# A change to a kernel

A Trainium2 kernel in raw Bass. Each change is traced through the code before it is run; then its result is given, and at the end why.

## The inputs

From the reference program:

~~~python
kernel_name = 'mk_perceiver_d1_seqx_r4_7cbc0b'
~~~

The reference program's inputs, by name, type and shape:

~~~text
x: float32 [32, 32, 256]
ctx_768: float32 [32, 257, 192]
mask_BxS2_bf1: bool [32, 257]
L0_xattn_Wq: float32 [256, 256]
L0_xattn_Wk: float32 [192, 256]
L0_xattn_Wv: float32 [192, 256]
L0_xattn_Wo: float32 [256, 256]
L0_attn_w_qkvff: float32 [1280, 256]
L0_attn_w_gated: float32 [256, 256]
L0_attn_b_gated: float32 [256]
L0_attn_w_proj: float32 [256, 256]
L0_attn_b_proj: float32 [256]
L0_attn_gn_w: float32 [256]
L0_attn_gn_b: float32 [256]
L0_attn_w_ff: float32 [256, 512]
L0_attn_rms_w: float32 [256]
L0_ffn_W1: float32 [1024, 256]
L0_ffn_b1: float32 [1024]
L0_ffn_W2: float32 [256, 1024]
L0_ffn_b2: float32 [256]
~~~

## The kernel

This version passes the check below. Parts that the changes do not touch are left out, as marked.

~~~python
from contextlib import ExitStack
import numpy as np
import concourse.bass as bass
from concourse import mybir
F32, F16, BF16, U8 = mybir.dt.float32, mybir.dt.float16, mybir.dt.bfloat16, mybir.dt.uint8
ALU = mybir.AluOpType
ACT = mybir.ActivationFunctionType
AX_X = mybir.AxisListType.X
B, S, C = 32, 32, 256
M, CC = 257, 192
H, HD = 16, 16
G, A = 4, 4
MF = 256
TB = 4
T = B // TB
P = 128
KR = CC - P
FF = 1024
BIG = 2.0 ** 126
HUGE = 3.0e38
EPS = 1e-5
SLOTS = 5
PASSED = {}
PE_PLAN = {0: [("T2", 2)], 2: [("O2", 3)], 4: [("ST", 2)], 5: [("Y", 2)], 6: [("XT", -1)], 7: [("Q", -1)],
           8: [("OT", 1)], 9: [("WO", 1), ("YT", 2)], 11: [("ACC", 2)], 12: [("T", 1)], 14: [("QK", 1)],
           15: [("G", 1)], 16: [("FF", 1), ("T3", 2)], 17: [("VR", 1)], 18: [("Ha", 2)], 19: [("Hb", 2)]}
ACT_PLAN = {6: [("y_squares", 2), ("XT", -1)], 7: [("Q", -1)], 10: [("squares_sum", 1)],
            12: [("T", 1)], 16: [("G", 1), ("T3", 2)], 17: [("VR", 1), ("FF", 1)], 18: [("Ha", 2)],
            19: [("Hb", 2)]}
DVE_PLAN = {0: [("Hb", 3), ("T2", 2)], 3: [("O2", 3), ("q_stats", -1)], 4: [("ST", 2)], 5: [("q_norm", -1), ("Y", 2)],
            6: [("y_variance", 2)], 7: [("Q", -1)], 8: [("OT", 1), ("y_norm", 2)], 9: [("WO", 1), ("YT", 2)], 10: [("norm", 1)],
            11: [("rms_norm", 1), ("ACC", 2)], 12: [("T", 1), ("ffn_norm", 2)],
            14: [("QK", 1)], 15: [("G", 1)], 16: [("T3", 2)], 17: [("gate", 1)], 19: [("Ha", 2)]}
POOL_PLAN = {0: [("low_b", 3), ("r_queries", 2)], 4: [("q_norm", -1)], 6: [("y_rstd", 2)],
             9: [("norm", 1)], 11: [("nrm", 1), ("ffn_norm", 2)], 12: [("out_bias", 2), ("residual", 1)],
             15: [("qk_sum", 1)], 17: [("gates", 1)], 18: [("v_blocks", 1)], 19: [("low_a", 2)]}
JOBS = {0: {3 + i: ("qkvff", i) for i in range(6)} | {9: ("gated", 0), 12: ("means", 0)},
        1: {0: ("w1", 0), 1: ("w1", 1), 2: ("w2", 0), 3: ("w2", 1), 4: ("wff", 0), 10: ("proj", 0)}}
ORDER = [(step, slot) for step in JOBS for slot in JOBS[step]]
JOB_COUNT = {place: number for number, place in enumerate(ORDER)}
TERNARY = {13: (0, 0), 14: (0, 1), 16: (1, 0), 17: (1, 1)}
FIRST_STEP = {15: "XT", 16: "Q"}
def job_of(t, slot, inside):
    if not inside and (t, slot) in JOB_COUNT:
        return JOB_COUNT[t, slot], *JOBS[t][slot]
    return None
def placed(t, b, later, inside):
    tile, place = t + (b + later) // TB, (b + later) % TB
    return (tile, place) if inside or 0 <= tile < T else None
def due(plan, slot, t, inside):
    first = not inside and t == 0
    if first and FIRST_STEP.get(slot) in [name for stages in plan.values() for name, _ in stages]:
        yield FIRST_STEP[slot], 1
    for name, lag in plan.get(slot, []):
        if first and name in FIRST_STEP.values():
            continue
        if inside or 0 <= t - lag < T:
            yield name, t - lag
def run_steps(engine, step):
    for t in range(3):
        step(t)
    with engine.Fori(3, T - 1) as t:
        step(t, True)
    for t in range(T - 1, T + 3):
        step(t)
def need(engine, semaphore, value):
    if isinstance(value, int) and value <= 0:
        return
    engine.wait_ge(semaphore, value)
def apart(engine, *waits):
    waits = [w for w in waits if not (isinstance(w[1], int) and w[1] <= 0)]
    for semaphore, value in waits:
        engine.wait_ge(semaphore, value)
    if any(not isinstance(value, int) for _, value in waits):
        engine.sem_inc(PASSED[engine], 1)
def block_kernel(nc, d, out, vl_dram, mask_dram):
    with ExitStack() as ctx:
        def sb(name, shape, dt=F32):
            return ctx.enter_context(nc.sbuf_tensor(name, shape, dt))
        def ps(name, shape):
            return ctx.enter_context(nc.psum_tensor(name, shape, F32))
        sems = {}
        def sem(name):
            if name not in sems:
                sems[name] = ctx.enter_context(nc.semaphore(name))
            return sems[name]
        ident = sb("ident", [P, P])
        ident16 = sb("ident16", [P, P], F16)
        ones = sb("ones", [P, P])
        halves = sb("halves", [P, 2, G * TB])
        cos_t = sb("cos_t", [P, 2 * C])
        sin_t = sb("sin_t", [P, 2 * C])
        decay = sb("decay", [P, 2, 2 * P])
        head_mask = sb("head_mask", [P, A])
        batch_mask = sb("batch_mask", [P, TB])
        wq = sb("wq", [P, 2, C])
        wkv32 = sb("wkv32", [P, 4, C])
        wkv_hi = sb("wkv_hi", [P, 4, C], F16)
        wkv_lo = sb("wkv_lo", [P, 4, C], F16)
        wo = sb("wo", [P, 2, C])
        qkvff_n = sb("qkvff_n", [P, 10, C])
        gated_n = sb("gated_n", [P, 2, C])
        proj_n = sb("proj_n", [P, 2, C])
        ff_n = sb("ff_n", [P, 2, 2 * C])
        w1_n = sb("w1_n", [P, 8, C])
        w2_n = sb("w2_n", [P, 2, FF])
        rms = sb("rms", [P, 2])
        b_gate = sb("b_gate", [P, 2])
        gn_w = sb("gn_w", [P, 2])
        gn_b = sb("gn_b", [P, 2])
        gn_w2 = sb("gn_w2", [P, 2])
        gn_b2 = sb("gn_b2", [P, 2])
        b1 = sb("b1", [P, 8])
        b_proj = sb("b_proj", [P, C])
        b2 = sb("b2", [P, C])
        qkvff_hi = sb("qkvff_hi", [P, 2, 5 * C], F16)
        qkvff_lo = sb("qkvff_lo", [P, 2, 5 * C], F16)
        gated_hi = sb("gated_hi", [P, 2, C], F16)
        gated_lo = sb("gated_lo", [P, 2, C], F16)
        wff = sb("wff", [P, 4, C])
        wproj = sb("wproj", [P, 2, C])
        w1_t = sb("w1_t", [P, 8, C], F16)
        w2_t = sb("w2_t", [P, 2, FF], F16)
        below = sb("below", [P, 2 * FF], F16)
        scratch = sb("scratch", [P, 2 * FF])
        w1 = sb("w1", [P, 2, FF], F16)
        w2 = sb("w2", [P, 8, C], F16)
        abs_sum = sb("abs_sum", [P, 2])
        mean_abs = sb("mean_abs", [P, 2])
        thr_up = sb("thr_up", [P, 2])
        thr_down = sb("thr_down", [P, 2])
        last_n = sb("last_n", [B, CC])
        last_t = sb("last_t", [P, 2, B])
        kl_hi = sb("kl_hi", [P, 2, B], F16)
        kl_lo = sb("kl_lo", [P, 2, B], F16)
        v_last = sb("v_last", [B, C])
        vl = sb("vl", [P, B, 64])
        xq = sb("xq", [P, C])
        q_stats = sb("q_stats", [P, 6])
        q_mv = sb("q_mv", [P, 2])
        q_ve = sb("q_ve", [P, 1])
        q_rstd = sb("q_rstd", [P, 1])
        xnq = sb("xnq", [P, C])
        xq_t = sb("xq_t", [P, 2, P])
        q_hi = sb("q_hi", [P, 2, P], F16)
        q_lo = sb("q_lo", [P, 2, P], F16)
        qbd_hi = sb("qbd_hi", [P, 2, TB, A, S], F16)
        qbd_lo = sb("qbd_lo", [P, 2, TB, A, S], F16)
        ctx_s = sb("ctx_s", [P, TB, 2, CC + KR])
        mask_u8 = sb("mask_u8", [B, M], U8)
        mask_all = sb("mask_all", [B, M], BF16)
        mask_b = sb("mask_b", [P, TB, M], BF16)
        c_hi = sb("c_hi", [P, 2, 4, P], F16)
        c_lo = sb("c_lo", [P, 2, 2, P], F16)
        k_hi = sb("k_hi", [P, 2, 2, M], F16)
        k_lo = sb("k_lo", [P, 2, 2, M], F16)
        v_s = sb("v_s", [P, TB, 2, G, 2, 64], F16)
        sm = sb("sm", [P, G, M])
        neg_max = sb("neg_max", [P, G])
        prob = sb("prob", [P, 2, G, M])
        sums = sb("sums", [P, TB, G])
        p_hi = sb("p_hi", [P, 2, 4, P], F16)
        p_lo = sb("p_lo", [P, 2, 4, P], F16)
        rsum = sb("rsum", [P, 2, G])
        last_pv = sb("last_pv", [P, TB, G, HD])
        o_raw = sb("o_raw", [P, 2, G, HD])
        o_sum = sb("o_sum", [P, 2, G, HD])
        o_c = sb("o_c", [P, TB, 64])
        o_t = sb("o_t", [P, 2, TB, S])
        xr = sb("xr", [P, C])
        x1 = sb("x1", [P, C])
        stats = sb("stats", [P, 6])
        mv = sb("mv", [P, 2])
        var_eps = sb("var_eps", [P, 1])
        rstd = sb("rstd", [P, 1])
        xn = sb("xn", [P, C])
        squares = sb("squares", [P, C])
        sum_sq = sb("sum_sq", [P, 1])
        nrm = sb("nrm", [P, 1])
        nrm_c = sb("nrm_c", [P, 1])
        rnrm = sb("rnrm", [P, 1])
        xu = sb("xu", [P, C])
        x_hi = sb("x_hi", [P, 4, P], F16)
        x_lo = sb("x_lo", [P, 4, P], F16)
        gate_b = sb("gate_b", [P, 2, P])
        gate_th = sb("gate_th", [P, 2, P])
        gate = sb("gate", [P, 2, P])
        gate_w = sb("gate_w", [P, 2, P])
        gate_o = sb("gate_o", [P, 2, P])
        below2 = scratch.bitcast(F16)[:, 0:2 * FF]
        qk_cos, qk_sin = scratch[:, 0:512], scratch[:, 512:1024]
        qk = scratch[:, 1024:1536].rearrange("p (k n) -> p k n", k=4)
        qk_t = scratch[:, 1536:2048].rearrange("p (k n) -> p k n", k=4)
        rbd = w2_n[:, 0, :].rearrange("p (m b a r) -> p m b a r", m=2, b=TB, a=A)
        vr = sb("vr", [P, C])
        vbd = w2_n[:, 1, :].rearrange("p (g b n) -> p g b n", g=G, b=TB)
        ff_g = sb("ff_g", [P, 4, P])
        st = sb("st", [P, 2, 2, P])
        y_sum = sb("y_sum", [P, TB * G])
        y_mean = sb("y_mean", [P, TB * G])
        y_ctr = sb("y_ctr", [P, TB * G, HD])
        y_sq = sb("y_sq", [P, TB * G, HD])
        y_ss = sb("y_ss", [P, TB * G])
        y_ve = sb("y_ve", [P, TB * G])
        y_rstd = sb("y_rstd", [P, TB * G])
        y_n = sb("y_n", [P, TB, G, HD])
        y_g = sb("y_g", [P, 2, TB, S])
        y_t = sb("y_t", [P, 2, TB, S])
        x_res = sb("x_res", [P, C])
        x_resb = sb("x_resb", [P, C])
        x2 = sb("x2", [P, C])
        f_stats = sb("f_stats", [P, 6])
        f_mv = sb("f_mv", [P, 2])
        f_ve = sb("f_ve", [P, 1])
        f_rstd = sb("f_rstd", [P, 1])
        f_xn = sb("f_xn", [P, C])
        f_hi = sb("f_hi", [P, 2, P], F16)
        f_lo = sb("f_lo", [P, 2, P], F16)
        h_g = w1_n[:, 0:4, :].rearrange("p k (i n) -> p (k i) n", i=2)
        h_hi = w1_t[:, 0:4, :].rearrange("p k (i n) -> p (k i) n", i=2)
        h_lo = w1_t[:, 4:8, :].rearrange("p k (i n) -> p (k i) n", i=2)
        x2b = sb("x2b", [P, C])
        y_out = sb("y_out", [P, C])
        p_ct = ps("p_ct", [P, 512])
# ... lines 225 to 230 left out
        def ax(ap, n):
            return ap.unsqueeze(2).broadcast_to([ap.shape[0], ap.shape[1], n])
        def by_group(w, k):
            return [w[:, k, P * h + 64 * pair:P * h + 64 * pair + 64].rearrange("p (g e) -> p g e", g=G)
                    for pair in range(2) for h in range(2)]
        def load_kv_weights(engine, w, i):
            engine.dma_start(wkv32[:, i, :], d[w][0:P, :]).then_inc(sem(f"{w}_in"), 16)
            engine.dma_start(wkv32[0:64, i + 1, :], d[w][P:CC, :]).then_inc(sem(f"{w}_in"), 16)
            engine.dma_start(wkv32[64:P, i + 1, :], d[w][P:CC, :]).then_inc(sem(f"{w}_in"), 16)
        def bank_of(job):
            return r1 if job % 2 == 1 and job < 12 else r0
        def by_head(w):
            return [w.rearrange("p (g a e) -> p a g e", g=G, a=A)[:, a, :, :] for a in range(A)]
# ... lines 244 to 248 left out
            def load_context(t, b):
                n = 4 * t + b
                need(sp, sem("ct_done"), n - 3)
                src = d["ctx"][bass.ds(n, 1), 0:MF, :].rearrange("o (j p) c -> p (o j) c", p=P)
                sp.dma_start(ctx_s[:, b, :, 0:CC], src).then_inc(sem(f"ctx_in{b}"), 16)
                sp.dma_start(ctx_s[:, b, :, CC:], src[:, :, P:CC]).then_inc(sem(f"ctx_in{b}"), 16)
            def load_mask(t, b):
                n = 4 * t + b
                need(sp, sem("masked"), 4 * (n - 3))
                sp.dma_start(mask_b[:, b, :], mask_dram[bass.ds(n, 1), :].broadcast_to([P, M])
                             ).then_inc(sem(f"mask_in{b}"), 16)
            def load_xq(t):
                need(sp, sem("xnq_ready"), t)
                sp.dma_start(xq[:, :], x_rows[bass.ds(t * P, P), :]).then_inc(sem("xq_in"), 16)
# ... lines 263 to 282 left out
            def load_last_values(first, last, loaded):
                for a in range(A):
                    sp.dma_start(vl[32 * a:32 * a + 32, first:last, :],
                                 vl_dram[first:last, 64 * a:64 * a + 64].unsqueeze(0).broadcast_to([S, last - first, 64])
                                 ).then_inc(sem(loaded), 16)
# ... lines 288 to 337 left out
        def _(pe):
# ... lines 339 to 419 left out
            def heads_transposed(o, rows):
                for b in range(TB):
                    for pair in range(2):
                        half = slice(64 * pair, 64 * pair + 64)
                        last = mm(o[half, 64 * b:64 * b + 64], rows[b], ident[:, half], start=True, stop=True)
                return last
            def OT(u):
                apart(pe, (sem("oc_ready"), 2 * u + 2))
                last = heads_transposed(r1, [o_c[:, b, :] for b in range(TB)])
                last.then_inc(sem("ot_done"), 1)
            def WO(u):
                if isinstance(u, int) and u == 0:
                    pe.wait_ge(sem("wo_in"), 64)
# ... lines 433 to 466 left out
            def Ha(u):
                pe.wait_ge(sem("f_hi_ready"), u + 1)
                pe.wait_ge(sem("f_lo_ready"), u + 1)
                if not (isinstance(u, int) and u + 1 == T):
                    pe.wait_ge(sem("vr_ready"), u + 2)
                hidden(u, r1, 0)
            def Hb(u):
                if not (isinstance(u, int) and u + 1 == T):
                    pe.wait_ge(sem("ff_g_ready"), u + 2)
                hidden(u, r0, 4)
# ... lines 477 to 487 left out
            def three(o, cols):
                for k in range(2):
                    mm(o, x_hi[:, 2 + k, :], qkvff_hi[:, k, cols], start=(k == 0), stop=False)
                    mm(o, x_hi[:, 2 + k, :], qkvff_lo[:, k, cols], start=False, stop=False)
                    last = mm(o, x_lo[:, 2 + k, :], qkvff_hi[:, k, cols], start=False, stop=(k == 1))
                return last
            def QK(u):
                pe.wait_ge(sem("x_hi_ready"), u + 1)
                pe.wait_ge(sem("x_lo_ready"), u + 1)
                three(r1[:, :], slice(0, 2 * C)).then_inc(sem("qk_done"), 1)
# ... lines 498 to 506 left out
            def VR(u):
                pe.wait_ge(sem("qk_taken"), 3 * (u + 1))
                need(pe, sem("f_lo_ready"), u)
                three(r1[:, 0:C], slice(2 * C, 3 * C)).then_inc(sem("vr_done"), 1)
# ... lines 511 to 548 left out
            def Y(u):
# ... lines 550 to 555 left out
                last.then_inc(sem("y_done"), 1)
            def YT(u):
                more = not isinstance(u, int) or u + 3 < T
                apart(pe, (sem("y_n_ready"), u + 1), (sem("q_lo_ready"), u + 4 if more else 0))
                last = heads_transposed(r0, [y_n[:, b, :, :] for b in range(TB)])
                last.then_inc(sem("yt_done"), 1)
            def ACC(u):
                pe.wait_ge(sem("y_t_ready"), u + 1)
                for e in range(4):
# ... lines 565 to 568 left out
            def weights(job, name, part):
# ... lines 570 to 620 left out
                last.then_inc(sem("job_done"), 1)
            stages = {"OT": OT, "WO": WO, "T3": T3, "XT": XT, "Q": Q, "T": TR, "G": GA, "QK": QK, "VR": VR, "Ha": Ha, "Hb": Hb,
                      "O2": O2, "FF": FFN, "T2": T2, "ST": ST, "Y": Y, "YT": YT, "ACC": ACC}
            pe.wait_ge(sem("ident_in"), 16)
            context_transposed(0, 0)
# ... lines 626 to 674 left out
        def _(act):
            def copy(o, i):
                return nc.scalar.activation(o, i, ACT.Copy)
            def context_high(t, b):
                n, par = 4 * t + b, b % 2
                act.wait_ge(sem("ct_done"), n + 1)
                need(act, sem("v_done"), n - 1)
                copy(c_hi[:, par, :, :], p_ct[:, :].rearrange("p (j n) -> p j n", j=4)).then_inc(sem("hi_done"), 1)
            def keys_high(t, b):
                n, par = 4 * t + b, b % 2
                act.wait_ge(sem("k_done"), n + 1)
                need(act, sem("s_done"), 4 * (n - 1))
                copy(k_hi[:, par, :, 0:MF], p_kv[:, :].rearrange("p (m n) -> p m n", m=2)).then_inc(sem("k_hi_ready"), 1)
            def exps(t, b, g):
                n, par = 4 * t + b, b % 2
                act.wait_ge(sem("masked"), 4 * n + g + 1)
                if g == 0:
                    need(act, sem("pt_done"), 2 * (n - 1))
                    need(act, sem("last_pv_ready"), n - 1)
                    if par == 0:
                        need(act, sem("rsum_ready"), 2 * t + b // 2 - 1)
                nc.scalar.activation(prob[:, par, g, :], sm[:, g, :], ACT.Exp, bias=neg_max[:, g:g + 1], scale=-1.0,
                                     accum_out=sums[:, b, g:g + 1]).then_inc(sem("exp_done"), 1)
            def probs_high(t, b, pair):
                n = 4 * t + b
                act.wait_ge(sem("pt_done"), 2 * n + 1 + pair)
                need(act, sem("pv_done"), 2 * n - 1 + pair)
                copy(p_hi[:, pair, :, :], p_pt[:, :].rearrange("p (j n) -> p j n", j=4)
                     ).then_inc(sem(f"p_hi{pair}_ready"), 1)
            def values_high(t, b):
                n = 4 * t + b
                act.wait_ge(sem("v_done"), n + 1)
                need(act, sem("pv_done"), 2 * (n - 3))
                copy(v_s[:, b, :, :, 0, :], p_kv[:, :].rearrange("p (j g n) -> p j g n", j=2, g=G)
                     ).then_inc(sem("v_hi_ready"), 1)
            def XT(u):
                act.wait_ge(sem("xt_done"), u + 1)
                need(act, sem("q_done"), u)
                copy(xq_t[:, :, :], r0[:, 0:C].rearrange("p (k n) -> p k n", k=2)).then_inc(sem("xq_t_ready"), 1)
            def Q(u):
                act.wait_ge(sem("q_done"), u + 1)
                need(act, sem("qbd_ready"), 4 * u)
                copy(q_hi[:, :, :], r0[:, 0:C].rearrange("p (k n) -> p k n", k=2)).then_inc(sem("q_hi_ready"), 1)
            def T3(u):
                act.wait_ge(sem("t3_done"), u + 1)
                need(act, sem("h_done"), 2 * u)
                copy(f_hi[:, :, :], r1[:, 0:C].rearrange("p (k n) -> p k n", k=2)).then_inc(sem("f_hi_ready"), 1)
            def hidden(u, bank, first):
                act.wait_ge(sem("h_done"), 2 * u + 1 + first // 4)
                for m in range(4):
                    nc.scalar.activation(h_g[:, first + m, :], bank[:, P * m:P * m + P], ACT.Gelu,
                                         bias=b1[:, first + m:first + m + 1]).then_inc(sem("h_g_ready"), 1)
            def Ha(u):
                need(act, sem("h_lo_ready"), 2 * u)
                hidden(u, r1, 0)
            def Hb(u):
                hidden(u, r0, 4)
            def squares_sum(u):
                act.wait_ge(sem("xn_ready"), u + 1)
                need(act, sem("nrm_ready"), u)
                nc.scalar.activation(squares[:, :], xn[:, :], ACT.Square,
                                     accum_out=sum_sq[:, :]).then_inc(sem("ss_ready"), 1)
            def TR(u):
                act.wait_ge(sem("tr_done"), u + 1)
                need(act, sem("ff_done"), u)
                copy(x_hi[:, :, :], r0[:, :].rearrange("p (k n) -> p k n", k=4)).then_inc(sem("x_hi_ready"), 1)
            def GA(u):
                act.wait_ge(sem("gate_b_ready"), u + 1)
                need(act, sem("gate_ready"), u)
                nc.scalar.activation(gate_th[:, :, :], gate_b[:, :, :], ACT.Tanh,
                                     scale=0.5).then_inc(sem("gate_th_ready"), 1)
            def VR(u):
                act.wait_ge(sem("vr_done"), u + 1)
                need(act, sem("vbd_ready"), u)
                copy(vr[:, :], r1[:, 0:C]).then_inc(sem("vr_ready"), 1)
            def FFN(u):
                act.wait_ge(sem("ff_done"), u + 1)
                need(act, sem("acc_done"), u)
                nc.scalar.activation(ff_g[:, :, :], r0[:, :].rearrange("p (k n) -> p k n", k=4),
                                     ACT.Gelu).then_inc(sem("ff_g_ready"), 1)
            def y_squares(u):
                act.wait_ge(sem("y_ctr_ready"), u + 1)
                need(act, sem("y_ss_ready"), u)
                nc.scalar.activation(y_sq[:, :, :], y_ctr[:, :, :], ACT.Square).then_inc(sem("y_sq_ready"), 1)
# ... lines 759 to 829 left out
        def _(dve):
# ... lines 831 to 840 left out
            def keys_low(t, b):
                n, par = 4 * t + b, b % 2
                dve.wait_ge(sem("k_hi_ready"), n + 1)
                need(dve, sem("s_done"), 4 * (n - 1))
                v.tensor_tensor(k_lo[:, par, :, 0:MF], p_kv[:, :].rearrange("p (m n) -> p m n", m=2),
                                k_hi[:, par, :, 0:MF], ALU.subtract).then_inc(sem("k_lo_ready"), 1)
            def values_low(t, b):
                n = 4 * t + b
                dve.wait_ge(sem("v_hi_ready"), n + 1)
                need(dve, sem("pv_done"), 2 * (n - 3))
                v.tensor_tensor(v_s[:, b, :, :, 1, :], p_kv[:, :].rearrange("p (j g n) -> p j g n", j=2, g=G),
                                v_s[:, b, :, :, 0, :], ALU.subtract).then_inc(sem("v_lo_ready"), 1)
            def mask_scores(t, b, g):
                n, par, half = 4 * t + b, b % 2, g % 2
                apart(dve, (sem("s_done"), 4 * n + g + 1), (sem(f"mask_in{b}"), 16 * (t + 1)),
                      (sem("exp_done"), 4 * (n - 1) + g + 1))
                v.tensor_tensor_reduce(sm[:, g, :], p_s[half][:, 0:M], mask_b[:, b, :], -(HD ** -0.5), HUGE,
                                       ALU.add, ALU.min, neg_max[:, g:g + 1]).then_inc(sem("masked"), 1)
            def probs_low(t, b, pair):
                n = 4 * t + b
                dve.wait_ge(sem(f"p_hi{pair}_ready"), n + 1)
                need(dve, sem("pv_done"), 2 * n - 1 + pair)
                v.tensor_tensor(p_lo[:, pair, :, :], p_pt[:, :].rearrange("p (j n) -> p j n", j=4),
                                p_hi[:, pair, :, :], ALU.subtract).then_inc(sem(f"p_lo{pair}_ready"), 1)
# ... lines 865 to 868 left out
                    need(dve, sem("oc_ready"), 2 * t + b // 2)
                    v.reciprocal(rsum[:, :, :], sums[:, b - 1:b + 1, :]).then_inc(sem("rsum_ready"), 1)
                dve.wait_ge(sem("pv_done"), 2 * n + 2)
                need(dve, sem("o_summed"), 2 * t + b // 2)
# ... lines 873 to 876 left out
            def statistics(u, x, st_, mv_, stats_sem, mv_sem, used_sem):
                need(dve, used_sem, u)
                v.bn_stats(st_[:, :], x[:, :]).then_inc(stats_sem, 1)
                apart(dve, (stats_sem, u + 1))
                v.bn_aggr(mv_[:, :], st_[:, :]).then_inc(mv_sem, 1)
            def q_stats_(u):
                dve.wait_ge(sem("xq_in"), 16 * (u + 1))
                statistics(u, xq, q_stats, q_mv, sem("q_stats_ready"), sem("q_mv_ready"), sem("xnq_ready"))
            def q_norm(u):
                dve.wait_ge(sem("q_rstd_ready"), u + 1)
                need(dve, sem("xt_done"), u)
                v.tensor_scalar(xnq[:, :], xq[:, :], q_mv[:, 0:1], q_rstd[:, 0:1], ALU.subtract, ALU.mult
                                ).then_inc(sem("xnq_ready"), 1)
            def Q(u):
                dve.wait_ge(sem("q_hi_ready"), u + 1)
                need(dve, sem("qbd_ready"), 4 * u)
                v.tensor_tensor(q_lo[:, :, :], r0[:, 0:C].rearrange("p (k n) -> p k n", k=2), q_hi[:, :, :],
                                ALU.subtract).then_inc(sem("q_lo_ready"), 1)
            def OT(u):
                dve.wait_ge(sem("ot_done"), u + 1)
                need(dve, sem("wo_done"), u)
                v.tensor_copy(o_t[:, :, :, :], r1[:, 0:C].rearrange("p (b h r) -> p h b r", b=TB, h=2)
                              ).then_inc(sem("ot_ready"), 1)
            def WO(u):
                dve.wait_ge(sem("wo_done"), u + 1)
                dve.wait_ge(sem("xr_in"), 16 * (u + 1))
# ... lines 903 to 906 left out
            def T3(u):
                dve.wait_ge(sem("f_hi_ready"), u + 1)
                need(dve, sem("h_done"), 2 * u)
                v.tensor_tensor(f_lo[:, :, :], r1[:, 0:C].rearrange("p (k n) -> p k n", k=2), f_hi[:, :, :],
                                ALU.subtract).then_inc(sem("f_lo_ready"), 1)
            def norm(u):
                dve.wait_ge(sem("rstd_ready"), u + 1)
                need(dve, sem("tr_done"), u)
                need(dve, sem("xres_ready"), 2 * u)
                v.tensor_scalar(xn[:, :], x1[:, :], mv[:, 0:1], rstd[:, 0:1], ALU.subtract, ALU.mult
                                ).then_inc(sem("xn_ready"), 1)
# ... lines 918 to 925 left out
            def high_hidden(u, half):
                dve.wait_ge(sem("h_g_ready"), 8 * u + 4 * half + 4)
                if half == 0:
                    need(dve, sem("o2_done"), u)
                part = slice(4 * half, 4 * half + 4)
                v.tensor_copy(h_hi[:, part, :], h_g[:, part, :]).then_inc(sem("h_hi_ready"), 1)
            def Ha(u):
                high_hidden(u, 0)
            def Hb(u):
                high_hidden(u, 1)
            def TR(u):
                dve.wait_ge(sem("x_hi_ready"), u + 1)
                need(dve, sem("ff_done"), u)
                v.tensor_tensor(x_lo[:, :, :], r0[:, :].rearrange("p (k n) -> p k n", k=4), x_hi[:, :, :],
                                ALU.subtract).then_inc(sem("x_lo_ready"), 1)
            def T2(u):
                dve.wait_ge(sem("t2_done"), u + 1)
                need(dve, sem("st_done"), u)
                need(dve, sem("rbd_ready"), u)
                v.tensor_copy(qk_t[:, :, :], r1[:, :].rearrange("p (k n) -> p k n", k=4)).then_inc(sem("qk_t_ready"), 1)
            def GA(u):
                dve.wait_ge(sem("g_done"), u + 1)
                need(dve, sem("gate_ready"), u)
                v.tensor_tensor(gate_b[:, :, :], r0[:, 0:C].rearrange("p (h n) -> p h n", h=2), ax(b_gate[:, :], P),
                                ALU.add).then_inc(sem("gate_b_ready"), 1)
            def QK(u):
                dve.wait_ge(sem("qk_done"), u + 1)
                need(dve, sem("qk_ready"), u)
                v.tensor_tensor(qk_cos[:, :], r1[:, :], cos_t[:, :], ALU.mult).then_inc(sem("qk_taken"), 1)
                v.tensor_tensor(qk_sin[:, 0::2], r1[:, 1::2], sin_t[:, 0::2], ALU.mult).then_inc(sem("qk_taken"), 1)
                v.tensor_tensor(qk_sin[:, 1::2], r1[:, 0::2], sin_t[:, 1::2], ALU.mult).then_inc(sem("qk_taken"), 1)
            def gate_out(u):
                dve.wait_ge(sem("gate_th_ready"), u + 1)
                need(dve, sem("gate_w_ready"), u)
                need(dve, sem("gate_o_ready"), u)
                v.scalar_tensor_tensor(out=gate[:, :, :], in0=gate_th[:, :, :], scalar=1.0, in1=gate_b[:, :, :],
                                       op0=ALU.add, op1=ALU.mult).then_inc(sem("gate_ready"), 1)
            def O2(u):
                dve.wait_ge(sem("o2_done"), u + 1)
                dve.wait_ge(sem("x2b_ready"), u + 1)
                dve.wait_ge(sem("out_free"), 16 * (u + 1))
                v.tensor_tensor(y_out[:, :], r1[:, 0:C], x2b[:, :], ALU.add).then_inc(sem("y_ready"), 1)
            def ST(u):
                dve.wait_ge(sem("st_done"), u + 1)
                need(dve, sem("y_done"), u)
                for half in range(2):
                    v.tensor_tensor(st[:, half, :, :].rearrange("p m n -> p (m n)"),
                                    p_r[:, 512 * half:512 * half + 256], decay[:, half, :], ALU.mult
                                    ).then_inc(sem("st_ready"), 1)
            def Y(u):
                dve.wait_ge(sem("y_done"), u + 1)
                grouped = r0[:, 0:C].rearrange("p (i n) -> p i n", n=HD)
                v.tensor_reduce(y_sum[:, :], grouped, AX_X, ALU.add).then_inc(sem("y_sum_ready"), 1)
                dve.wait_ge(sem("y_sum_ready"), u + 1)
                v.tensor_scalar(y_mean[:, :], y_sum[:, :], 1.0 / HD, None, ALU.mult).then_inc(sem("y_mean_ready"), 1)
                dve.wait_ge(sem("y_mean_ready"), u + 1)
                need(dve, sem("y_sq_ready"), u)
                v.tensor_tensor(y_ctr[:, :, :], grouped, ax(y_mean[:, :], HD), ALU.subtract
                                ).then_inc(sem("y_ctr_ready"), 1)
            def y_variance(u):
                dve.wait_ge(sem("y_sq_ready"), u + 1)
                need(dve, sem("y_ve_ready"), u)
                v.tensor_reduce(y_ss[:, :], y_sq[:, :, :], AX_X, ALU.add).then_inc(sem("y_ss_ready"), 1)
            def y_norm(u):
                dve.wait_ge(sem("y_rstd_ready"), u + 1)
                need(dve, sem("yt_done"), u)
                v.tensor_tensor(y_n[:, :, :, :].rearrange("p b g n -> p g b n"),
                                y_ctr[:, :, :].rearrange("p (g b) n -> p g b n", g=G),
                                y_rstd[:, :].rearrange("p (g b) -> p g b", g=G).unsqueeze(3).broadcast_to([P, G, TB, HD]),
                                ALU.mult
                                ).then_inc(sem("y_n_ready"), 1)
            def YT(u):
                dve.wait_ge(sem("yt_done"), u + 1)
                dve.wait_ge(sem("gate_w_ready"), u + 1)
                need(dve, sem("acc_done"), u)
                v.tensor_tensor(y_g[:, :, :, :], r0[:, 0:C].rearrange("p (b h r) -> p h b r", b=TB, h=2),
                                gate_w[:, :, :].rearrange("p h (b r) -> p h b r", b=TB), ALU.mult
                                ).then_inc(sem("y_g_ready"), 1)
                dve.wait_ge(sem("y_g_ready"), u + 1)
                dve.wait_ge(sem("gate_o_ready"), u + 1)
                v.tensor_tensor(y_t[:, :, :, :].rearrange("p h b r -> p h (b r)"),
                                y_g[:, :, :, :].rearrange("p h b r -> p h (b r)"), gate_o[:, :, :], ALU.add
                                ).then_inc(sem("y_t_ready"), 1)
            def ACC(u):
                dve.wait_ge(sem("acc_done"), u + 1)
                dve.wait_ge(sem("xres_ready"), 2 * (u + 1))
                need(dve, sem("x2b_ready"), u)
                v.tensor_tensor(x2[:, :], r0[:, 0:C], x_resb[:, :], ALU.add).then_inc(sem("x2_ready"), 1)
                dve.wait_ge(sem("x2_ready"), u + 1)
                statistics(u, x2, f_stats, f_mv, sem("f_stats_ready"), sem("f_mv_ready"), sem("f_xn_ready"))
            def ffn_norm(u):
                dve.wait_ge(sem("f_rstd_ready"), u + 1)
                need(dve, sem("t3_done"), u)
                v.tensor_scalar(f_xn[:, :], x2[:, :], f_mv[:, 0:1], f_rstd[:, 0:1], ALU.subtract, ALU.mult
                                ).then_inc(sem("f_xn_ready"), 1)
            def ternary(i, half):
                w, tern, n = ((w1_n, w1_t, 4), (w2_n, w2_t, 1))[i]
                blocks = slice(n * half, n * half + n)
                cols = slice(FF * half, FF * half + FF)
                flat = w[:, blocks, :].rearrange("p k n -> p (k n)")
                if i == 0:
                    v.tensor_scalar(below[:, cols], flat, thr_down[:, 0:1], None, ALU.is_lt
                                    ).then_inc(sem("below_ready"), 1)
                    dve.wait_ge(sem("below_ready"), half + 1)
                else:
                    dve.wait_ge(sem("below2_ready"), half + 1)
                v.scalar_tensor_tensor(out=tern[:, blocks, :].rearrange("p k n -> p (k n)"), in0=flat,
                                       scalar=thr_up[:, i:i + 1], in1=(below if i == 0 else below2)[:, cols], op0=ALU.is_gt,
                                       op1=ALU.subtract).then_inc(sem("ternary_ready"), 1)
            def weights(job, name, part):
                bank = bank_of(job)
                dve.wait_ge(sem("job_done"), job + 1)
                dve.wait_ge(sem("job_hi"), job + 1)
                if name == "qkvff":
                    k, lot = part // 3, part % 3
                    w = 512 if lot < 2 else 256
                    cols = slice(512 * lot, 512 * lot + w)
                    last = v.scalar_tensor_tensor(out=qkvff_lo[:, k, cols], in0=bank[:, 0:w], scalar=rms[:, k:k + 1],
                                                  in1=qkvff_hi[:, k, cols], op0=ALU.mult, op1=ALU.subtract)
                elif name == "gated":
                    for k in range(2):
                        for o, i, hi in zip(by_group(gated_lo, k), by_head(bank[:, 256 * k:256 * k + 256]),
                                            by_group(gated_hi, k)):
                            last = v.tensor_tensor(o, i, hi, ALU.subtract)
                elif name == "wff":
                    last = v.tensor_copy(wff[:, 2:4, :], r1[:, :].rearrange("p (k n) -> p k n", k=2))
                elif name == "proj":
                    last = v.tensor_copy(wproj[:, 1, :], bank[:, C:2 * C])
                elif name == "w1":
                    last = v.tensor_copy(w1[:, part, 512:1024], bank.bitcast(F16)[:, 512:1024])
                elif name == "w2":
                    last = v.tensor_copy(w2[:, 4 * part + 2:4 * part + 4, :],
                                         bank.bitcast(F16)[:, 512:1024].rearrange("p (k n) -> p k n", k=2))
                else:
                    v.tensor_scalar(mean_abs[:, :], bank[:, 0:2], 1.0 / (FF * C), 1e-8, ALU.mult, ALU.max
                                    ).then_inc(sem("mean_abs_ready"), 1)
                    dve.wait_ge(sem("mean_abs_ready"), 1)
                    v.tensor_scalar(thr_up[:, :], mean_abs[:, :], 0.5, None, ALU.mult).then_inc(sem("thr_ready"), 1)
                    v.tensor_scalar(thr_down[:, :], mean_abs[:, :], -0.5, None, ALU.mult).then_inc(sem("thr_ready"), 1)
                    dve.wait_ge(sem("thr_ready"), 2)
                    dve.sem_inc(sem("job_lo"), 1)
                    return
                last.then_inc(sem("job_lo"), 1)
            context_low(0, 0)
            dve.wait_ge(sem("last_tr"), 1)
            v.tensor_copy(last_t[:, 0, :], r0[:, 0:B]).then_inc(sem("last_t_ready"), 1)
            v.tensor_copy(last_t[0:64, 1, :], r0[0:64, B:2 * B]).then_inc(sem("last_t_ready"), 1)
            dve.wait_ge(sem("wkv_split"), 1)
            v.tensor_tensor(wkv_lo[:, :, :], wkv32[:, :, :], wkv_hi[:, :, :], ALU.subtract
                            ).then_inc(sem("wkv_split"), 1)
            q_stats_(0)
            q_norm(0)
            keys_low(0, 0)
            dve.wait_ge(sem("last_kv"), 1)
            for a in range(A):
                last = v.tensor_copy(v_last[:, 64 * a:64 * a + 64].rearrange("p (g n) -> p g n", g=G),
                                     r1[0:B, 256:512].rearrange("p (g a n) -> p a g n", g=G, a=A)[:, a, :, :])
            last.then_inc(sem("v_last_ready"), 1)
            dve.wait_ge(sem("kl_hi_ready"), 1)
            v.tensor_tensor(kl_lo[:, :, :], r1[:, 0:2 * B].rearrange("p (m n) -> p m n", m=2), kl_hi[:, :, :],
                            ALU.subtract).then_inc(sem("k_last_ready"), 1)
            values_low(0, 0)
            Q(0)
            context_low(0, 1)
            v.tensor_copy(ident16[:, :], ident[:, :]).then_inc(sem("ident16_ready"), 1)
            stages = {"Q": Q, "OT": OT, "WO": WO, "T3": T3, "norm": norm, "rms_norm": rms_norm, "Ha": Ha, "Hb": Hb, "T": TR, "T2": T2, "G": GA,
                      "QK": QK, "gate": gate_out, "O2": O2, "q_stats": q_stats_, "q_norm": q_norm, "ST": ST, "Y": Y,
                      "y_variance": y_variance, "y_norm": y_norm, "YT": YT, "ACC": ACC, "ffn_norm": ffn_norm}
            def step(t, inside=False):
                for slot in range(TB * SLOTS):
                    b, part = slot // SLOTS, slot % SLOTS
                    now, before, before2, next1, next2 = (placed(t, b, k, inside) for k in (0, -1, -2, 1, 2))
                    if part == 0 and now:
                        mask_scores(t, b, 0)
                        mask_scores(t, b, 1)
                    if part == 1 and before:
                        probs_low(*before, 0)
                    if part == 2 and next1:
                        keys_low(*next1)
                    if part == 2 and now:
                        mask_scores(t, b, 2)
                        mask_scores(t, b, 3)
                    if part == 2 and before2:
                        output_taken(*before2)
                    if part == 3 and before:
                        probs_low(*before, 1)
                    if part == 4 and next1:
                        values_low(*next1)
                    if part == 4 and next2:
                        context_low(*next2)
                    if job_of(t, slot, inside):
                        weights(*job_of(t, slot, inside))
                    if not inside and t == 0 and slot in TERNARY:
                        ternary(*TERNARY[slot])
                    for name, u in due(DVE_PLAN, slot, t, inside):
                        stages[name](u)
            run_steps(dve, step)
        @blk.gpsimd
        def _(pool):
            PASSED[pool] = sem("pool_passed")
            g_ = nc.gpsimd
            def rstd_of(u, mv_, ve, rs, mv_sem, used_sem, ve_sem, rs_sem):
                apart(pool, (mv_sem, u + 1), (used_sem, u))
                g_.tensor_scalar(ve[:, :], mv_[:, 1:2], EPS, None, ALU.add).then_inc(ve_sem, 1)
                pool.wait_ge(ve_sem, u + 1)
                g_.tensor_tensor(rs[:, :], ve[:, :], halves[:, 0, 0:1], ALU.pow).then_inc(rs_sem, 1)
            def last_key(t, b):
                n, par = 4 * t + b, b % 2
                need(pool, sem("s_done"), 4 * (n - 1))
                g_.tensor_copy(k_hi[:, par, :, MF:M], kl_hi[:, :, bass.ds(n, 1)])
                g_.tensor_copy(k_lo[:, par, :, MF:M], kl_lo[:, :, bass.ds(n, 1)]).then_inc(sem("klast_ready"), 1)
            def last_value(t, b):
                n, par = 4 * t + b, b % 2
                pool.wait_ge(sem("exp_done"), 4 * n + 4)
                need(pool, sem("o_summed"), 2 * t + b // 2 - 1)
                g_.tensor_tensor(last_pv[:, b, :, :], vl[:, bass.ds(n, 1), :].rearrange("p o (g n) -> p (o g) n", g=G),
                                 prob[:, par, :, MF:M].broadcast_to([P, G, HD]), ALU.mult
                                 ).then_inc(sem("last_pv_ready"), 1)
            def output_scaled(t, b):
                pair = 2 * t + b // 2
                pool.wait_ge(sem("rsum_ready"), pair + 1)
                pool.wait_ge(sem("o_taken"), 4 * (4 * t + b + 1))
                need(pool, sem("oc_ready"), pair)
                g_.tensor_tensor(o_sum[:, :, :, :], o_raw[:, :, :, :], last_pv[:, b - 1:b + 1, :, :], ALU.add
                                 ).then_inc(sem("o_summed"), 1)
                pool.wait_ge(sem("o_summed"), pair + 1)
                need(pool, sem("ot_done"), t)
                g_.tensor_tensor(o_c[:, b - 1:b + 1, :].rearrange("p b (g n) -> p (b g) n", g=G),
                                 o_sum[:, :, :, :].rearrange("p b g n -> p (b g) n"),
                                 ax(rsum[:, :, :].rearrange("p b g -> p (b g)"), HD), ALU.mult
                                 ).then_inc(sem("oc_ready"), 1)
            def queries(u, b):
                n = 4 * u + b
                if b == 0:
                    pool.wait_ge(sem("q_lo_ready"), u + 1)
                need(pool, sem("s_done"), 4 * (n - 4) + 4)
                for q, spread in ((q_hi, qbd_hi), (q_lo, qbd_lo)):
                    last = g_.tensor_tensor(spread[:, :, b, :, :],
                                            q[:, :, S * b:S * b + S].unsqueeze(2).broadcast_to([P, 2, A, S]),
                                            head_mask[:, :].unsqueeze(1).unsqueeze(3).broadcast_to([P, 2, A, S]),
                                            ALU.mult)
                last.then_inc(sem("qbd_ready"), 1)
            def norm(u):
                rstd_of(u, mv, var_eps, rstd, sem("mv_ready"), sem("xn_ready"), sem("var_eps_ready"), sem("rstd_ready"))
            def nrm_(u):
                pool.wait_ge(sem("ss_ready"), u + 1)
                need(pool, sem("nrm_c_ready"), u)
                g_.tensor_tensor(nrm[:, :], sum_sq[:, :], halves[:, 1, 0:1], ALU.pow).then_inc(sem("nrm_ready"), 1)
            def low_hidden(u, half):
                pool.wait_ge(sem("h_hi_ready"), 2 * u + half + 1)
                if half == 0:
                    need(pool, sem("o2_done"), u)
                part = slice(4 * half, 4 * half + 4)
                g_.tensor_tensor(h_lo[:, part, :], h_g[:, part, :], h_hi[:, part, :], ALU.subtract
                                 ).then_inc(sem("h_lo_ready"), 1)
            def low_a(u):
                low_hidden(u, 0)
            def low_b(u):
                low_hidden(u, 1)
            def ternary_below(half):
                if half == 0:
                    pool.wait_ge(sem("thr_ready"), 2)
                g_.tensor_scalar(below2[:, FF * half:FF * half + FF], w2_n[:, half, :], thr_down[:, 1:2],
                                 None, ALU.is_lt).then_inc(sem("below2_ready"), 1)
            def q_norm(u):
                rstd_of(u, q_mv, q_ve, q_rstd, sem("q_mv_ready"), sem("xnq_ready"), sem("q_ve_ready"), sem("q_rstd_ready"))
            def residual(u):
                pool.wait_ge(sem("xn_ready"), u + 1)
                need(pool, sem("x2_ready"), u)
                g_.tensor_tensor(x_res[:, :], x1[:, :], xn[:, :], ALU.add).then_inc(sem("xres_ready"), 1)
                pool.wait_ge(sem("xres_ready"), 2 * u + 1)
                g_.tensor_tensor(x_resb[:, :], x_res[:, :], b_proj[:, :], ALU.add).then_inc(sem("xres_ready"), 1)
            def qk_sum(u):
                pool.wait_ge(sem("qk_taken"), 3 * (u + 1))
                need(pool, sem("t2_done"), u)
                g_.tensor_tensor(qk[:, :, :].rearrange("p k n -> p (k n)"), qk_cos[:, :], qk_sin[:, :], ALU.add
                                 ).then_inc(sem("qk_ready"), 1)
            def v_blocks(u):
                pool.wait_ge(sem("vr_ready"), u + 1)
                need(pool, sem("y_done"), u)
                g_.tensor_tensor(vbd[:, :, :, :],
                                 vr[:, :].rearrange("p (g n) -> p g n", g=G).unsqueeze(2).broadcast_to([P, G, TB, 64]),
                                 batch_mask[:, :].unsqueeze(1).unsqueeze(3).broadcast_to([P, G, TB, 64]), ALU.mult
                                 ).then_inc(sem("vbd_ready"), 1)
            def gates(u):
                pool.wait_ge(sem("gate_ready"), u + 1)
                need(pool, sem("y_t_ready"), u)
                g_.tensor_tensor(gate_w[:, :, :], gate[:, :, :], ax(gn_w2[:, :], P), ALU.mult
                                 ).then_inc(sem("gate_w_ready"), 1)
                g_.tensor_tensor(gate_o[:, :, :], gate[:, :, :], ax(gn_b2[:, :], P), ALU.mult
                                 ).then_inc(sem("gate_o_ready"), 1)
            def r_queries(u):
                pool.wait_ge(sem("qk_t_ready"), u + 1)
                need(pool, sem("st_done"), u)
                for m in range(2):
                    last = g_.tensor_tensor(
                        rbd[:, m, :, :, :],
                        qk_t[:, m, :].rearrange("p (b r) -> p b r", b=TB).unsqueeze(2).broadcast_to([P, TB, A, S]),
                        head_mask[:, :].unsqueeze(1).unsqueeze(3).broadcast_to([P, TB, A, S]), ALU.mult)
                last.then_inc(sem("rbd_ready"), 1)
            def y_rstd_(u):
                apart(pool, (sem("y_ss_ready"), u + 1), (sem("y_n_ready"), u))
                g_.tensor_scalar(y_ve[:, :], y_ss[:, :], 1.0 / HD, EPS, ALU.mult, ALU.add).then_inc(sem("y_ve_ready"), 1)
                pool.wait_ge(sem("y_ve_ready"), u + 1)
                g_.tensor_tensor(y_rstd[:, :], y_ve[:, :], halves[:, 0, :], ALU.pow).then_inc(sem("y_rstd_ready"), 1)
            def ffn_norm(u):
                rstd_of(u, f_mv, f_ve, f_rstd, sem("f_mv_ready"), sem("f_xn_ready"), sem("f_ve_ready"), sem("f_rstd_ready"))
            def out_bias(u):
                pool.wait_ge(sem("x2_ready"), u + 1)
                need(pool, sem("y_ready"), u)
                g_.tensor_tensor(x2b[:, :], x2[:, :], b2[:, :], ALU.add).then_inc(sem("x2b_ready"), 1)
            g_.memset(halves[:, 0, :], -0.5).then_inc(sem("halves_ready"), 1)
            g_.memset(halves[:, 1, :], 0.5).then_inc(sem("halves_ready"), 1)
            g_.memset(ones[:, :], 1.0).then_inc(sem("ones_ready"), 1)
            pool.wait_ge(sem("halves_ready"), 2)
            pool.wait_ge(sem("mask_u8_in"), 16)
            g_.tensor_scalar(mask_all[:, :], mask_u8[:, :], 1.0, BIG, ALU.subtract, ALU.mult
                             ).then_inc(sem("mask_ready"), 1)
            q_norm(0)
            pool.wait_ge(sem("k_last_ready"), 1)
            last_key(0, 0)
            pool.wait_ge(sem("masks_in"), 32)
            for b in range(TB):
                queries(0, b)
            stages = {"norm": norm, "nrm": nrm_, "low_a": low_a, "low_b": low_b, "q_norm": q_norm, "residual": residual,
                      "qk_sum": qk_sum, "v_blocks": v_blocks, "gates": gates, "r_queries": r_queries,
                      "y_rstd": y_rstd_, "ffn_norm": ffn_norm, "out_bias": out_bias}
            queries_at = {9: [0, 1], 13: [2], 18: [3]}
            def step(t, inside=False):
                for slot in range(TB * SLOTS):
                    b, part = slot // SLOTS, slot % SLOTS
                    before, next1 = placed(t, b, -1, inside), placed(t, b, 1, inside)
                    pair = placed(t, b, -2, inside) if b % 2 == 1 else None
                    if part == 1 and before:
                        if not inside and before in ((0, 0), (1, 0)):
                            pool.wait_ge(sem("vl_in" if t == 0 else "vl_rest_in"), 64)
                        last_value(*before)
                    if part == 2 and pair:
                        output_scaled(*pair)
                    if part == 2 and next1:
                        last_key(*next1)
                    if inside or t + 1 < T:
                        first = not inside and t == 0
                        for place in (range(TB) if slot == 18 else []) if first else queries_at.get(slot, []):
                            queries(t + 1, place)
                    if not inside and t == 0 and slot == 15:
                        pool.wait_ge(sem("vec_in"), 16 * 3 * A)
                        g_.tensor_scalar(gn_w2[:, :], gn_w[:, :], 0.5, None, ALU.mult).then_inc(sem("gn_ready"), 1)
                        g_.tensor_scalar(gn_b2[:, :], gn_b[:, :], 0.5, None, ALU.mult).then_inc(sem("gn_ready"), 1)
                        pool.wait_ge(sem("gn_ready"), 2)
                    if not inside and t == 0 and slot in (14, 15):
                        ternary_below(slot - 14)
                    for name, u in due(POOL_PLAN, slot, t, inside):
                        stages[name](u)
            run_steps(pool, step)
def tables():
    f = np.float32
    p = np.arange(P)
    t = {"ident": np.eye(P, dtype=f)}
    t["head_mask"] = ((p[:, None] % 64) // HD == np.arange(A)[None, :]).astype(f)
    t["batch_mask"] = (p[:, None] // S == np.arange(TB)[None, :]).astype(f)
    half = C // 2
    pos = np.arange(S, dtype=f)
    angle = pos[:, None] * (f(1.0) / f(10000.0) ** (np.arange(half, dtype=f) / f(half)))[None, :]
    base = (np.arange(0, C, 2, dtype=f) + f(0.4 * C)) / f(1.4 * C)
    scale = base[None, :] ** ((pos - f(S // 2)) / f(128))[:, None]
    cos = np.repeat(np.concatenate([np.cos(angle) * scale, np.cos(angle) / scale], 1), 2, axis=1)
    sin = np.repeat(np.concatenate([np.sin(angle) * scale, np.sin(angle) / scale], 1), 2, axis=1)
    sin = sin * np.tile(np.array([-1.0, 1.0], f), C)[None, :]
    t["cos_t"] = np.tile(cos, (TB, 1)).astype(f)
    t["sin_t"] = np.tile(sin, (TB, 1)).astype(f)
    gamma = f(1.0) - f(2.0) ** (f(-5.0) - np.arange(H, dtype=f))
    diff = np.arange(S)[None, :] - np.arange(S)[:, None]
    by_head = np.where(diff[None] >= 0, gamma[:, None, None] ** np.maximum(diff, 0)[None].astype(f), 0) * HD ** -0.5
    by_head = by_head.reshape(2, 2, A, S, S).transpose(3, 1, 0, 2, 4).reshape(S, 2 * 2 * A * S)
    t["decay"] = np.tile(by_head, (TB, 1)).astype(f)
    return t
def kernel(**inputs):
    import concourse.bacc as bacc
    from concourse.bass_utils import run_bass_kernel_spmd as run
    nc = bacc.Bacc("TRN2", target_bir_lowering=False, num_devices=1)
    names = {"x": "x", "ctx": "ctx_768", "mask": "mask_BxS2_bf1", "wq": "L0_xattn_Wq", "wk": "L0_xattn_Wk",
             "wv": "L0_xattn_Wv", "wo": "L0_xattn_Wo", "qkvff": "L0_attn_w_qkvff", "gated": "L0_attn_w_gated",
             "b_gate": "L0_attn_b_gated", "proj": "L0_attn_w_proj", "b_proj": "L0_attn_b_proj",
             "gn_w": "L0_attn_gn_w", "gn_b": "L0_attn_gn_b", "wff": "L0_attn_w_ff", "rms": "L0_attn_rms_w",
             "w1": "L0_ffn_W1", "b1": "L0_ffn_b1", "w2": "L0_ffn_W2", "b2": "L0_ffn_b2"}
    host = {k: np.ascontiguousarray(inputs[v]) for k, v in names.items()}
    host["x"] = host["x"].reshape(B * S, C)
    host["mask"] = host["mask"].view(np.uint8)
    host.update(tables())
    arrays, d = {}, {}
    for k, a in host.items():
        arrays[f"in_{k}"] = a
        d[k] = nc.dram_tensor(f"in_{k}", a.shape, mybir.dt.from_np(a.dtype), kind="ExternalInput").ap()
    out = nc.dram_tensor("out", (B * S, C), F32, kind="ExternalOutput").ap()
    vl_dram = nc.dram_tensor("vl_dram", (B, C), F32, kind="Internal").ap()
    mask_dram = nc.dram_tensor("mask_dram", (B, M), BF16, kind="Internal").ap()
    block_kernel(nc, d, out, vl_dram, mask_dram)
    r = run(nc, [arrays], core_ids=[0])
    return r.results[0]["out"].reshape(B, S, C)
~~~

## The check

Each version is built for the chip and then run in the instruction-level simulator with its race detector on. The run must end, and the outputs must be finite and agree with the reference within bounds. A version can fail by a data race, a semaphore race, a deadlock, NaN or inf, wrong values, a read of memory that it has not written, or a refusal by the build. The simulator fills memory that was never written with NaN and refuses most reads of bytes that still belong to an earlier tile.

## Change 1, to the kernel above

~~~diff
--- before.py
+++ after.py
@@ -22,16 +22,16 @@
 SLOTS = 5
 PASSED = {}
 PE_PLAN = {0: [("T2", 2)], 2: [("O2", 3)], 4: [("ST", 2)], 5: [("Y", 2)], 6: [("XT", -1)], 7: [("Q", -1)],
-           8: [("OT", 1)], 9: [("WO", 1), ("YT", 2)], 11: [("ACC", 2)], 12: [("T", 1)], 14: [("QK", 1)],
+           8: [("OT", 1)], 9: [("WO", 1)], 10: [("YT", 2)], 11: [("ACC", 2)], 12: [("T", 1)], 14: [("QK", 1)],
            15: [("G", 1)], 16: [("FF", 1), ("T3", 2)], 17: [("VR", 1)], 18: [("Ha", 2)], 19: [("Hb", 2)]}
 ACT_PLAN = {6: [("y_squares", 2), ("XT", -1)], 7: [("Q", -1)], 10: [("squares_sum", 1)],
             12: [("T", 1)], 16: [("G", 1), ("T3", 2)], 17: [("VR", 1), ("FF", 1)], 18: [("Ha", 2)],
             19: [("Hb", 2)]}
 DVE_PLAN = {0: [("Hb", 3), ("T2", 2)], 3: [("O2", 3), ("q_stats", -1)], 4: [("ST", 2)], 5: [("q_norm", -1), ("Y", 2)],
-            6: [("y_variance", 2)], 7: [("Q", -1)], 8: [("OT", 1), ("y_norm", 2)], 9: [("WO", 1), ("YT", 2)], 10: [("norm", 1)],
+            6: [("y_variance", 2)], 7: [("Q", -1)], 8: [("OT", 1)], 9: [("WO", 1), ("y_norm", 2)], 10: [("norm", 1), ("YT", 2)],
             11: [("rms_norm", 1), ("ACC", 2)], 12: [("T", 1), ("ffn_norm", 2)],
             14: [("QK", 1)], 15: [("G", 1)], 16: [("T3", 2)], 17: [("gate", 1)], 19: [("Ha", 2)]}
-POOL_PLAN = {0: [("low_b", 3), ("r_queries", 2)], 4: [("q_norm", -1)], 6: [("y_rstd", 2)],
+POOL_PLAN = {0: [("low_b", 3), ("r_queries", 2)], 4: [("q_norm", -1)], 7: [("y_rstd", 2)],
              9: [("norm", 1)], 11: [("nrm", 1), ("ffn_norm", 2)], 12: [("out_bias", 2), ("residual", 1)],
              15: [("qk_sum", 1)], 17: [("gates", 1)], 18: [("v_blocks", 1)], 19: [("low_a", 2)]}
 JOBS = {0: {3 + i: ("qkvff", i) for i in range(6)} | {9: ("gated", 0), 12: ("means", 0)},
~~~

### Trace

1. The diff has one hunk with four moves.
- PE `YT` (lag 2) goes from slot 9 to 10. It writes r0, reads `y_n`, waits on `y_n_ready` and `q_lo_ready`, and increments `yt_done`.
- DVE `y_norm` (lag 2) goes from slot 8 to 9, behind `WO`. It touches `y_n`, `y_ctr`, `y_rstd`, `y_rstd_ready`, `yt_done`, `y_n_ready`.
- DVE `YT` (lag 2) goes from slot 9 to 10, behind `norm`. It touches r0, `y_g`, `y_t`, `gate_w`, `gate_o`, `y_t_ready`.
- POOL `y_rstd` (lag 2) goes from slot 6 to 7. It touches `y_ss`, `y_ve`, `y_rstd`, `y_ve_ready`, `y_rstd_ready`.
No shape, operand or wait value changes. With T = 8 and lag 2, the moved stages run at t = 2..9 (u = 0..7). Jobs exist at t = 0 and 1 only, so no job shares a step with them.

2. POOL order. Slot 7 has b = 1, part = 2. The step body runs `output_scaled(*pair)` with pair = placed(t, 1, -2) = (t-1, 3), then `last_key(t, 2)`, and only then the plan stages. So `y_rstd(t-2)` now follows both of these. Can either wait on something downstream of `y_rstd`, namely DVE `y_norm` in slot 9?
- `output_scaled(t-1, 3)` waits on `rsum_ready` and `o_taken`. Both come from `output_taken(*before2)` in DVE slot 7, which precedes slot 9.
- It also needs `ot_done` ≥ t-1, from PE `OT(t-2)` in the previous step.
- `last_key(t, 2)` has n = 4t+2 and needs `s_done` ≥ 4t+4: the scores of (t, 0). DVE already consumes those at slots 0 and 2 (`mask_scores` waits up to 4n+4).
At t = 2 these are pair 5 and `s_done` ≥ 36 for n = 10: 4·(10-1) = 36 = 16t+4. The count above is therefore 16t+4 rather than 4t+4, and it still means batch (t, 0). No cycle forms here.

3. Correction to the pair in step 2: at t = 2 the place is (1, 3), so pair = 2·1 + 1 = 3, with `rsum_ready` ≥ 4 and `o_taken` ≥ 32. The producer is still DVE slot 7. That function's printed waits are `oc_ready` ≥ 3, `o_summed` ≥ 3 (earlier POOL work) and `pv_done` ≥ 16 (PE). At t = 8 the pair is (7, 3) and `next1` is None. At t = 9 both are None and `y_rstd(7)` runs alone.

4. `y_ss` and `y_rstd` hazards. `y_rstd_` does `apart(pool, (y_ss_ready, u+1), (y_n_ready, u))`, which orders the read of `y_ss` and the overwrite of `y_rstd`. `y_variance(u+1)` needs `y_ve_ready` ≥ u+1 before rewriting `y_ss`. These waits hold in any slot.

5. DVE slot 9 is now `WO(t-1)`, `y_norm(t-2)`. `WO` waits `wo_done` ≥ t from PE slot 9, and PE `WO` sits ahead of PE `YT` in both versions. PE `OT(t-1)` in slot 8 needs `oc_ready` ≥ 2t, from POOL slot 7, which precedes `y_rstd`. `y_norm` needs `yt_done` ≥ u from the previous step. `y_ctr` is rewritten by `Y(u+1)` one step later on the same engine, behind its waits on `y_sum_ready` and `y_mean_ready`. No backward wait.

6. DVE slot 10 runs `mask_scores(t, 2, 0/1)`, `norm(t-1)`, `YT(t-2)`. `norm` waits `rstd_ready` from POOL slot 9 `norm`, which needs `mv_ready` from DVE `WO` in slot 9. Does `mask_scores` block on PE work behind PE `YT`? PE `YT` itself waits only on DVE slots 7 (`q_lo_ready` ≥ u+4 = t+2, from `Q(t+1)`) and 9. The question reduces to whether DVE work up to slot 9's `y_norm` needs PE work issued after `YT`. `YT` moved later in PE's stream, so the PE work behind it is a subset of what was behind it before. The newly preceding DVE work is `values_low(t, 2)`, `context_low(t, 3)` and `WO`. These preceded DVE `YT` in slot 9 already, but not `y_norm`. The PE `step`, `values` and `context_transposed` are left out. Under the stage-last layout of the printed DVE and POOL steps, slot-9 producers precede a slot-10 stage.

7. Bank r0. PE `YT` overwrites r0 after `q_lo_ready` ≥ u+4, which closes the `Q` reads (ACT's read is covered through `q_hi_ready`). For u = 5..7 `more` is false, since no `Q(t+1)` exists. `y_n_ready` ≥ u+1 then covers the `Y` reads of r0 through `y_ctr_ready` → `y_sq` → `y_ss` → `y_rstd`. PE `ACC` in slot 11 waits `y_t_ready` ≥ u+1, after the r0 read that produces `y_g`. No other r0 stage sits in slots 9–11.

8. Does any unguarded access lose an implicit order? DVE `YT` now follows `norm`, on disjoint buffers. POOL `gates(u+1)` needs `y_t_ready` ≥ u+1. POOL `y_rstd` previously waited on DVE slot 6 before slot 7's work, but `output_scaled` waits on DVE slot 7 itself. `last_key` follows it. PE slot-10 attention work no longer sits behind `y_n_ready`, but it uses the attention banks with their own semaphores. Each semaphore of the moved stages keeps one incrementing engine and its count per step.

9. Weighing. No printed wait points backward and no guard is lost. The riskiest new access is PE `YT` writing r0 in slot 10, closed by `apart(pe, (y_n_ready, u+1), (q_lo_ready, ...))` and by `ACC`'s `y_t_ready` wait. The remaining risk is a cycle through the unprinted PE step. The forecast is a pass.

Verdict before the run: it passes the check (chance of passing: 85 in 100).

### Result

The version failed with a data race.

~~~text
RaceCondition: Single-core race (core 0)
READ(last_pv) without proper synchronization with prior op WRITE(last_pv) which is Pool instruction #338, but this READ is only synchronized with Pool instructions through #337.
Prior Instruction I-6219 :  PL TensorTensor wait:S[o_summed]>=14 out=[dt.float32@last_pv_set+192:[[256, 128], [1, 64]]] in=[dt.float32@vl_set+1984:[[2048, 128], [1, 64]], dt.float32@prob_set+1284:[[2056, 128], [257, 4], [0, 16]]] op=AluOpType.mult  update:S[last_pv_ready]++1
Current Instruction I-6223 :  PL TensorTensor wait:S[oc_ready]>=15 out=[dt.float32@o_sum_set:[[128, 128], [1, 128]]] in=[dt.float32@o_raw_set:[[128, 128], [1, 128]], dt.float32@last_pv_set+128:[[256, 128], [1, 128]]] op=AluOpType.add  update:S[o_summed]++1
~~~

## Trying a fix

The prior operation, Pool #338, is `last_value(7, 3)`: it writes `last_pv` at offset 192 from `vl` at 1984 = 64·31, in slot 1 of t = 8. The current one is the first add of `output_scaled(7, 3)` in slot 7, pair 15, reading `last_pv` from 128. No printed wait there names `last_pv_ready`. Before the change, `y_rstd(6)` in slot 6 waited for `y_ve_ready`, raised by a Pool instruction behind the write, which ordered it by accident. The POOL_PLAN line moves that wait behind the read. Earlier, `q_norm` in slot 4 gives such a wait up to t = 6, and `last_key` likely does through PE; t = 8 has neither. The last pair needs its own wait, `last_pv_ready` ≥ 32. At slot 17, pairs follow `residual`'s self-wait or likely the `last_key` chain.

~~~diff
--- before.py
+++ after.py
@@ -1146,4 +1146,6 @@
                 pool.wait_ge(sem("rsum_ready"), pair + 1)
                 pool.wait_ge(sem("o_taken"), 4 * (4 * t + b + 1))
+                if isinstance(t, int) and 4 * t + b + 1 == B:
+                    pool.wait_ge(sem("last_pv_ready"), B)
                 need(pool, sem("oc_ready"), pair)
                 g_.tensor_tensor(o_sum[:, :, :, :], o_raw[:, :, :, :], last_pv[:, b - 1:b + 1, :, :], ALU.add
~~~

The wait for 32 counts the increment of `last_value(7, 3)` itself, the last of the 32, so the write is complete before the add and no uncounted increment exists. That producer is already issued in slot 1 and needs nothing from slot 7, so no cycle forms. The loop gains no register wait. The remaining risks are another access in the last two steps that leaned on the old place of `y_rstd`, and the left-out PE code; both look small. Chance of passing: 88 in 100.

The patched version passed the check.

The run confirms that waiting for `last_pv_ready` ≥ 32 before the add of `output_scaled(7, 3)` removes the race; the patched version was not run on a chip. It cures the reported fault and keeps all four moves. Pair (6, 3) at t = 7 still rests on a chain guessed from left-out lines; a wait of its own on `last_pv_ready` would name the writer directly. At t = 0, slot 17 is covered by the printed `gn_ready` wait.

## Why change 1 failed

The rule comes from the message: with no explicit drain between, a Pool read counts as ordered only through the latest Pool instruction whose completion has been waited for, directly or through another engine. Issue order on the same queue does not supply it.

In the passing kernel the cover was `pool.wait_ge(sem("y_ve_ready"), u + 1)` in slot 6, a wait on Pool's own later instruction. It stood ahead of the read only because of the slot, as plan stages come last in a slot.

Harm on a chip is not settled: the Trainium skill's GPSIMD Engine Reference describes stale reads of partitions written by a different core, and here each partition stays with one core.

The trace in hindsight. Step 8 asked the right question and answered half of it: "POOL `y_rstd` previously waited on DVE slot 6 before slot 7's work, but `output_scaled` waits on DVE slot 7 itself." It counted the `y_ss_ready` wait and passed over the one on `y_ve_ready`, which tracks Pool's own progress. No step listed the buffers that `output_scaled` reads; `last_pv` appears nowhere in the trace. Between the write and that read, Pool in the failing version waits on `rsum_ready`, `o_taken` and `oc_ready`; the waits of `output_scaled` on `o_summed` and `ot_done` come after the read.

Step 3 reached the failing trip ("At t = 8 the pair is (7, 3) and `next1` is None") but used it for the search for cycles. Listing Pool's slots 1 to 7 at t = 8 would have shown the write followed directly by the read, and the patched version puts its one new wait between them. Step 9's "no guard is lost" is therefore false. The slips in step 2 (4t+4, pair 5) were corrected in steps 2 and 3.

To carry over. Do this for every trip, the drain trips included, where other stages that happen to supply the order may no longer be due.
